# A change to a kernel

A Trainium2 kernel in raw Bass. Each change is traced through the code before it is run; then its result is given, and at the end why.

## The inputs

From the reference program:

~~~python
kernel_name = 'mk_metaformer_d1_conv_nchw256_0f2dba'
_drawn_inputs = setup_inputs
def setup_inputs(seed: int = 0):
    np.random.seed(seed)
    _w = jnp.asarray
    def _rec_inputs():
        import jax
        import jax.numpy as jnp
        _gk = jax.random.key(seed)
        x = -0.0009896 + 1 * jax.random.normal(jax.random.fold_in(_gk, 1), (2, 256, 56, 56), jnp.float32)
        return x
    x = _rec_inputs()
    def _L0_conv_setup():
        import jax, jax.numpy as jnp
        import numpy as np
        K = 7
        NH = 8
        def _window_start(L, k):
            i = jnp.arange(L)
            return jnp.clip(i - k // 2, 0, L - k)
        key = jax.random.key(seed)
        ks = jax.random.split(key, 5)
        B, C, H, W = (2, 256, 56, 56)
        return {'x': jax.random.normal(ks[0], (B, C, H, W), dtype=jnp.float32), 'w_qkv': jax.random.normal(ks[1], (3 * C, C), dtype=jnp.float32) * 0.02, 'b_qkv': jnp.zeros((3 * C,), dtype=jnp.float32), 'rpb': jax.random.normal(ks[2], (NH, 2 * K - 1, 2 * K - 1), dtype=jnp.float32) * 0.02, 'w_proj': jax.random.normal(ks[3], (C, C), dtype=jnp.float32) * 0.02, 'b_proj': jnp.zeros((C,), dtype=jnp.float32)}
    _L0_conv_all = _L0_conv_setup()
    _L0_conv_in = {k: v for k, v in _L0_conv_all.items() if k in ('w_qkv', 'b_qkv', 'rpb', 'w_proj', 'b_proj', )}
    del _L0_conv_all
    def _L0_ffn_setup():
        import jax, jax.numpy as jnp
        import numpy as np
        TOP_K = 2
        key = jax.random.key(seed)
        ks = jax.random.split(key, 4)
        B, L, D, H, E = (8, 4096, 256, 1024, 8)
        s = 0.02
        return {'x': jax.random.normal(ks[0], (B, L, D), jnp.float32), 'Wg': jax.random.normal(ks[1], (D, E), jnp.float32) * s, 'bg': jnp.zeros((E,), jnp.float32), 'W1': jax.random.normal(ks[2], (E, D, H), jnp.float32) * s, 'b1': jnp.zeros((E, H), jnp.float32), 'W2': jax.random.normal(ks[3], (E, H, D), jnp.float32) * s, 'b2': jnp.zeros((E, D), jnp.float32)}
    _L0_ffn_all = _L0_ffn_setup()
    _L0_ffn_in = {k: v for k, v in _L0_ffn_all.items() if k in ('Wg', 'bg', 'W1', 'b1', 'W2', 'b2', )}
    del _L0_ffn_all
    return {
        "x": x,
        "L0_conv_w_qkv": _L0_conv_in["w_qkv"],
        "L0_conv_b_qkv": _L0_conv_in["b_qkv"],
        "L0_conv_rpb": _L0_conv_in["rpb"],
        "L0_conv_w_proj": _L0_conv_in["w_proj"],
        "L0_conv_b_proj": _L0_conv_in["b_proj"],
        "L0_ffn_Wg": _L0_ffn_in["Wg"],
        "L0_ffn_bg": _L0_ffn_in["bg"],
        "L0_ffn_W1": _L0_ffn_in["W1"],
        "L0_ffn_b1": _L0_ffn_in["b1"],
        "L0_ffn_W2": _L0_ffn_in["W2"],
        "L0_ffn_b2": _L0_ffn_in["b2"],
    }
def setup_inputs(seed=0):
    import zlib
    import numpy as np
    out = dict(_drawn_inputs(seed))
    spreads = {'L0_conv_b_qkv': (0.0, 0.1),
     'L0_conv_b_proj': (0.0, 0.1),
     'L0_ffn_bg': (0.0, 0.1),
     'L0_ffn_b1': (0.0, 0.307),
     'L0_ffn_b2': (0.0, 0.1)}
    factors = {'L0_conv_w_qkv': 3.096, 'L0_conv_rpb': 28.237}
    for name, (base, spread) in spreads.items():
        noise = np.random.default_rng([zlib.crc32(name.encode()), seed]).standard_normal(out[name].shape)
        drawn = base * np.exp(spread * noise) if base else spread * noise
        out[name] = jnp.asarray(drawn.astype(out[name].dtype))
    for name, factor in factors.items():
        out[name] = (out[name] * factor).astype(out[name].dtype)
    return out
~~~

## The kernel

This version passes the check below. Parts that the changes do not touch are left out, as marked.

~~~python
import concourse.bass as bass
from concourse import mybir
from contextlib import ExitStack
F32 = mybir.dt.float32
F16 = mybir.dt.float16
BF16 = mybir.dt.bfloat16
I32 = mybir.dt.int32
U32 = mybir.dt.uint32
ALU = mybir.AluOpType
ACT = mybir.ActivationFunctionType
AX = mybir.AxisListType
B, C, H, W = 2, 256, 56, 56
TOKENS = B * H * W
KC = C // 128
NH, HD, WIN = 8, 32, 7
HALF = WIN // 2
QR, QC = 8, 8
TQ = QR * QC
QT = 112
HP = NH // 2
VW = 4 * HD + 2
VROW = HP * VW
KR, KCOL = QR + WIN - 1, QC + WIN - 1
KEYS = KR * KCOL
BANDS = H // QR
COLS = W // QC
BAND = QR * W
# ... lines 28 to 35 stand in the diff
PAD_R, PAD_C = BIAS_R + QR - 1, BIAS_C + QC - 1
RPB = 2 * WIN - 1
E, FH = 8, 1024
HC = FH // 128
ST = 256
CHOICES = 2 * TOKENS
NT = (CHOICES + E * (ST - 1)) // ST
SLOTS = NT * ST
CAP = TOKENS + ST
# ... lines 45 to 48 left out
WSCALE = 64.0
EW = KC * FH
WCH = EW // 2
MAXT = (TOKENS + ST - 1) // ST
BLK = 2 * TPG
def row_offset(r):
    return 0 if r == 0 else (-2 * HALF if r == BANDS - 1 else -HALF)
def key_col(t):
    return min(max(QC * t - HALF, 0), W - KCOL)
def split_on_act(act, w_in, hi):
    act.activation(hi, w_in, ACT.Copy, scale=WSCALE)
    return act.activation(w_in, w_in, ACT.Copy, scale=WSCALE)
def stage_a(nc, x, wqkv, bqk, bv, rpb, w1, ident, rpb_pad, rpb_cols, qk_hi, qk_lo, v_rows, bias, w1s):
    with ExitStack() as c:
        def sb(name, shape, dt):
            return c.enter_context(nc.sbuf_tensor(name, shape, dt))
        def sem(name):
            return c.enter_context(nc.semaphore(name))
# ... lines 67 to 84 left out
        v_sb = sb("a_v", [QT, 2, TPG * HP, VW], F16)
# ... lines 86 to 121 left out
        def by_row(t2):
            return t2.rearrange("p (r t w) -> p r t w", r=QR, t=COLS)
        def by_tile(buf, s, m):
            return buf[:, s, m, :].rearrange("p (r w t) -> p r t w", r=QR, t=COLS) if m < 2 else by_row(buf[:, s, m, :])
        def w1_part(n, e, s):
            return w1s[:, bass.ds(e, 1), n, s * WCH:(s + 1) * WCH].rearrange("p a n -> p (a n)")
        with nc.Block() as block:
            @block.sync
            def _(sp):
                def load(s, tok):
                    sp.dma_start(xg[:, s], x[bass.ds(tok, BAND), :].rearrange("(t p) c -> p t c", p=QT)
                                 ).then_inc(x_in[s], 16)
                def load_w1(s, e):
                    sp.dma_start(w1_in[:, s], w1[:, bass.ds(e, 1), s * WCH:(s + 1) * WCH
                                                 ].rearrange("p a n -> p (a n)")).then_inc(w1_ld[s], 16)
                def step(s, tok, e, left):
# ... lines 138 to 145 left out
                    sp.dma_start(qk_hi[:, :, bass.ds(tok, BAND)], o_hi[:, s]).then_inc(stored_hi[s], 16)
                    sp.dma_start(qk_lo[:, :, bass.ds(tok, BAND)], o_lo[:, s]).then_inc(stored_lo[s], 16)
                    sp.wait_ge(v_out, s + 1)
                    sp.dma_start(v_rows[bass.ds(tok, BAND), :].rearrange("(t p) c -> p t c", p=QT),
                                 v_sb[:, s].rearrange("p (t h) d -> p t (h d)", t=TPG)).then_inc(stored_v[s], 16)
                load(0, 0)
                sp.dma_start(id_a[:, :], ident).then_inc(ident_in, 16)
# ... lines 153 to 177 left out
            def _(dve):
# ... lines 179 to 193 left out
                def scale(s):
# ... lines 195 to 207 left out
                def step(s, last):
# ... lines 209 to 212 left out
                    for m in range(4):
                        dve.wait_ge(qh_ok, m + 1)
                        b = b_qk[:, m:m + 1]
                        if m < 2:
                            for t in range(COLS):
                                low = dve.scalar_tensor_tensor(
# ... lines 219 to 221 left out
                                    ALU.add, ALU.subtract)
                        else:
                            low = dve.scalar_tensor_tensor(o_lo[:, s, m, :], ps_q[:, m, 0:BAND], b, o_hi[:, s, m, :],
                                                           ALU.add, ALU.subtract)
                        if m == 0 and not last:
                            scale(1 - s)
# ... lines 228 to 235 left out
                    for t in range(0, TPG, 2):
                        dve.wait_ge(v_ok, t // 2 + 1)
                        add = dve.tensor_tensor(v_f[:, s, t:t + 2, :],
                                                ps_v[0:QT, t // 2, :].rearrange("p (t c) -> p t c", t=2),
                                                b_v[:, :].rearrange("p (a c) -> p a c", a=1).to_broadcast([QT, 2, C]),
                                                ALU.add)
                        add.then_inc(vf_ok if t else v_read, 1)
# ... lines 243 to 247 left out
                scale(0)
# ... lines 249 to 262 left out
            def _(act):
# ... lines 264 to 266 left out
                def roots(s):
                    act.wait_ge(var_ok, 1)
                    act.sem_inc(var_ok, -1)
                    act.activation(sd[:, s, :], st2[:, s, :, 1], ACT.Sqrt, bias=eps[:, :]).then_inc(sd_ok, 1)
# ... lines 271 to 278 left out
                def step(s, e, last):
# ... lines 280 to 283 left out
                    for m in range(4):
                        act.wait_ge(q_ok, m + 1)
                        act.activation(by_tile(o_hi, s, m), by_row(ps_q[:, m, 0:BAND]), ACT.Identity,
                                       bias=b_qk[:, m:m + 1]).then_inc(qh_ok, 1)
# ... lines 288 to 295 left out
                    act.copy(v_sb[:, s, :, 0:2 * HD], v_f[:, s].rearrange("p t (h d) -> p (t h) d", h=HP)
# ... lines 297 to 311 left out
            def _(pool):
                def split_w1(s, e, first):
                    pool.wait_ge(w1_hi, 1)
                    pool.sem_inc(w1_hi, -1)
                    for a, b in ((0, 128), (128, WCH)):
                        low = pool.tensor_tensor(w1_part(1, e, s)[:, a:b], w1_in[:, s, a:b], w1_part(0, e, s)[:, a:b],
                                                 ALU.subtract)
                        if a == 0 and not first:
# ... lines 320 to 323 left out
                pool.dma_start(pad[:, QR - 1:QR - 1 + RPB, QC - 1:QC - 1 + RPB], rpb).then_inc(pad_in, 16)
# ... lines 325 to 327 left out
                for j in range(QC):
                    pool.dma_start(rpb_cols[j], rpb_pad[:, :, QC - 1 - j:QC - 1 - j + BIAS_C]).then_inc(pad_in, 16)
                for s in range(2):
                    split_w1(s, 0, True)
                pool.wait_ge(pad_in, 32 + 16 * QC)
                for i in range(QR):
                    for h in range(2):
                        pool.dma_start(bias[h * TQ + i * QC:h * TQ + (i + 1) * QC],
                                       rpb_cols[:, h * HP:(h + 1) * HP, QR - 1 - i:QR - 1 - i + BIAS_R, :]
                                       ).then_inc(pad_in, 16)
                with pool.Fori(0, GROUPS // 2) as i:
                    for s in range(2):
                        pool.wait_ge(vh_ok, 1)
                        pool.sem_inc(vh_ok, -1)
                        pool.tensor_tensor(v_sb[:, s, :, 2 * HD + 2:VW],
                                           v_f[:, s].rearrange("p t (h d) -> p (t h) d", h=HP),
                                           v_sb[:, s, :, 0:2 * HD], ALU.subtract).then_inc(v_out, 1)
                        split_w1(s, i + 1, False)
                pool.wait_ge(pad_in, 32 + 16 * QC + 32 * QR)
            @block.tensor
            def _(pe):
# ... lines 349 to 358 left out
                def step(s, last):
                    pe.wait_ge(xt_ok, 1)
                    pe.sem_inc(xt_ok, -1)
                    for m in range(4):
                        for n in range(3 * KC):
                            (w, xx), k = parts[n % 3], n // 3
                            mm = pe.matmul(ps_q[:, m, 0:BAND], w[:, k, m * 128:(m + 1) * 128], xx[:, s, k, :],
# ... lines 366 to 369 left out
                    for t in range(TPG):
                        if last and t % 2 == 0:
                            pe.wait_ge(v_read, GROUPS - 1 + t // 2)
                        for n in range(3 * KC):
                            (w, xx), k = parts[n % 3], n // 3
                            mm = pe.matmul(ps_v[0:QT, t // 2, (t % 2) * C:(t % 2 + 1) * C],
                                           xx[:, s, k, t * QT:(t + 1) * QT], w[:, k, 2 * C:3 * C],
# ... lines 377 to 386 left out
def stage_b(nc, qk_hi, qk_lo, v_rows, bias, q_mask, k_mask, ident16, attn):
    with ExitStack() as c:
        def sb(name, shape, dt):
            return c.enter_context(nc.sbuf_tensor(name, shape, dt))
        def sem(name):
            return c.enter_context(nc.semaphore(name))
        K2 = 2 * KEYS
        LANES = 2 * TQ
        PVW = 2 * HD + 2
        id_b = sb("b_ident", [128, 128], F16)
        q_st1 = sb("b_q1", [128, 2, HP, 2, BAND], F16)
        q_st2 = sb("b_q2", [96, 2, HP, 2, BAND], F16)
        k_st1 = sb("b_k1", [128, 2, HP, KR * W], F16)
        k_st2 = sb("b_k2", [96, 2, HP, KR * W], F16)
        v_st = sb("b_v", [CK, COLS, 2, VROW], F16)
# ... lines 402 to 407 stand in the diff
        ps_s = c.enter_context(nc.psum_tensor("b_ps_s", [128, 4, 512], F32))
        ps_p = c.enter_context(nc.psum_tensor("b_ps_p", [128, 2, 1024], F16))
        ps_o = c.enter_context(nc.psum_tensor("b_ps_o", [128, 2, 512], F32))
        ident_in = sem("b_ident_in")
        q_mask_in = sem("b_q_mask_in")
# ... lines 413 to 418 stand in the diff
        p_ok = sem("b_p_ok")
        hi_ok = sem("b_hi_ok")
        lo_ok = sem("b_lo_ok")
        t_ok = sem("b_t_ok")
        pt_ok = sem("b_pt_ok")
        o_ok = sem("b_o_ok")
        norm = sem("b_norm")
        scaled = sem("b_scaled")
        o_free = sem("b_o_free")
# ... lines 428 to 434 stand in the diff
        SPS = COLS * SPT
        STEPS = TP * SPT
        CAST_LAG, READ_LAG, T_LAG, EVAC_LAG, V_LAG = 1, 4, 4, 4, 6
        NORM_LAG, FREE_LAG = 8, 9
        def earlier(k, lag, first):
# ... lines 440 to 445 stand in the diff
                sp.dma_start(id_b[:, :], ident16).then_inc(ident_in, 16)
                k_rows = ((k_st1, 0, 0, qk_hi), (k_st1, 32, 0, qk_lo), (k_st1, 64, 1, qk_hi),
                          (k_st1, 96, 1, qk_lo), (k_st2, 0, 0, qk_hi), (k_st2, 32, 1, qk_hi))
                q_rows = ((q_st1, 0, 0, qk_hi), (q_st1, 32, 0, qk_hi), (q_st1, 64, 1, qk_hi),
                          (q_st1, 96, 1, qk_hi), (q_st2, 0, 0, qk_lo), (q_st2, 32, 1, qk_lo))
                def load_k(s, r0, rows):
                    for dst, row, h, src in rows:
                        sp.dma_start(dst[row:row + 32, s, :, :],
                                     src[:, 2 + h, bass.ds(s * H * W + r0 * W, KR * W)].rearrange("(h d) n -> d h n", d=HD)
                                     ).then_inc(band_in[s], 16)
                def load_q(s, r, rows):
                    for dst, row, h, src in rows:
                        sp.dma_start(dst[row:row + 32, s, :, h, :],
                                     src[:, h, bass.ds(s * H * W + r * BAND, BAND)].rearrange("(h d) n -> d h n", d=HD)
                                     ).then_inc(band_in[s], 16)
                def load_mask(s, r):
                    cls = 0 if r == 0 else (2 if r == BANDS - 1 else 1)
                    sp.dma_start(k_st2[64:96, s], k_mask[cls].rearrange("p (a n) -> p a n", a=1
                                                                       ).to_broadcast([32, HP, KR * W])
                                 ).then_inc(band_in[s], 16)
                def load_part(s, r, r0, part):
                    if part in (0, 1):
                        load_k(s, r0, k_rows[3 * part:3 * part + 3])
                    elif part in (2, 3):
                        load_q(s, r, q_rows[3 * part - 6:3 * part - 3])
                    elif isinstance(r, int):
                        load_mask(s, r)
                    else:
# ... lines 474 to 489 stand in the diff
                                load_v(1, t, r0)
                            elif r_next is not None:
                                load_v(0, t, r0_next)
                            if r_next is not None and 1 <= t <= 5:
                                if t == 1:
                                    sp.wait_ge(qk_used, s + 1)
                                load_part(s, r_next, r0_next, t - 1)
                    if r_next is not None:
                        sp.sem_inc(qk_used, -2)
                    sp.sem_inc(o_out, -TP)
                for part in (0, 1, 4):
                    load_part(0, 0, 0, part)
                sp.wait_ge(q_clear, 2)
                for part in (2, 3):
                    load_part(0, 0, 0, part)
                for s in range(2):
                    sp.dma_start(q_st2[64:96, s].rearrange("p a h n -> p (a h) n"),
                                 q_mask.rearrange("p (a n) -> p a n", a=1).to_broadcast([32, 2 * HP, BAND])
                                 ).then_inc(q_mask_in, 16)
                for t in range(COLS):
# ... lines 510 to 512 left out
                pair(0, 0, 1, QR - HALF)
                with sp.Fori(1, BANDS - 2) as r:
                    pair(r, r * QR - HALF, r + 1, (r + 1) * QR - HALF)
                pair(BANDS - 2, (BANDS - 2) * QR - HALF, BANDS - 1, H - KR)
                pair(BANDS - 1, H - KR, None, None)
            @block.tensor
            def _(pe):
# ... lines 520 to 523 left out
                def scores(j):
                    s, t = j // SPS, j // SPT % COLS
                    if j % SPS == 0:
                        pe.wait_ge(band_in[s], 13 * 16)
                        pe.sem_inc(band_in[s], -13 * 16)
                    for u in range(2):
                        hp = 2 * (j % SPT) + u
                        for rows, q, k in ((128, q_st1, k_st1), (96, q_st2, k_st2)):
# ... lines 532 to 538 stand in the diff
                def transposes(j):
                    for u in range(2):
                        for half in range(2):
                            for n in range(2):
                                m = 4 * u + 2 * half + n
                                last = pe.transpose(ps_p[:, j % 2, m * LANES:(m + 1) * LANES],
                                                    p16[:, j % 4, half * K2 + u * KEYS + n * CK:][:, 0:128], id_b[:, :])
                    last.then_inc(t_ok, 1)
                def values(j, signal=None):
                    n = j // SPT
                    t = n % COLS
                    if j % SPT == 0:
                        pe.wait_ge(o_free, 1)
                        pe.sem_inc(o_free, -1)
                        pe.wait_ge(v_in[t], 32)
                        pe.sem_inc(v_in[t], -32)
                    for u in range(2):
                        hp = 2 * (j % SPT) + u
                        terms = [(m, half, part) for m in range(2) for half, part in ((0, 0), (0, 1), (1, 0))]
                        for i, (m, half, part) in enumerate(terms):
                            width = 2 * HD if part else PVW
                            at = hp * VW + part * PVW
                            last = pe.matmul(ps_o[:, n % 2, hp * PVW:hp * PVW + width], pt_sb[:, j % 4, 4 * u + 2 * half + m, :],
                                             v_st[:, t, m, at:at + width], start=i == 0, stop=i == len(terms) - 1)
# ... lines 563 to 566 left out
                def pair(first, last):
                    used = {q: 0 for q in (lo_ok, pt_ok)}
                    def take(q):
                        used[q] += 1
                        pe.wait_ge(q, used[q])
                    for k in range(STEPS + (V_LAG if last else 0)):
                        tr, va = (earlier(k, lag, first) for lag in (T_LAG, V_LAG))
                        if tr is not None and tr < STEPS:
                            take(lo_ok)
                        band_done = scores(k) if k < STEPS else False
                        if va is not None:
                            take(pt_ok)
                        if tr is not None and tr < STEPS:
                            transposes(tr)
                        if va is not None:
                            values(va, qk_used if band_done else None)
                    for q, n in used.items():
                        pe.sem_inc(q, -n)
                pair(True, False)
                with pe.Fori(1, BANDS - 1):
                    pair(False, False)
                pair(False, True)
            @block.vector
# ... lines 590 to 607 stand in the diff
                        dve.wait_ge(q, used[q])
                    def cast(j):
                        used[p_ok] += 2
                        dve.wait_ge(p_ok, used[p_ok])
                        dve.tensor_copy(p16[:, j % 4, 0:K2], s_sb[:, j % 4, :]).then_inc(hi_ok, 1)
                    def heads(n):
                        return ps_o[:, n % 2, 0:HP * PVW].rearrange("p (a d) -> p a d", d=PVW)
                    def invert(n):
                        take(o_ok)
                        dve.reciprocal(inv[:, n % 2, :], heads(n)[:, :, 2 * HD]).then_inc(norm, 1)
                    def normalise(n):
                        dve.wait_ge(stored[n % COLS], 32)
                        dve.sem_inc(stored[n % COLS], -32)
                        take(norm)
                        for h in range(2):
                            lanes = slice(h * TQ, (h + 1) * TQ)
                            done = dve.tensor_tensor(
                                o_sb[lanes, n % COLS], heads(n)[lanes, :, h * HD:(h + 1) * HD],
                                inv[lanes, n % 2, :].rearrange("p (a b) -> p a b", b=1).to_broadcast([TQ, HP, HD]),
                                ALU.mult)
                        done.then_inc(scaled, 1)
                    def release():
                        take(scaled)
                        dve.sem_inc(o_out, 1)
# ... lines 632 to 642 stand in the diff
                        if ca is not None and ca < STEPS:
                            cast(ca)
                        if n is not None:
                            normalise(n)
# ... lines 647 to 656 stand in the diff
            def _(act):
                def exponential(j, u):
                    act.wait_ge(m_ok, 2 * j + u + 1)
                    p = s_sb[:, j % 4, u * KEYS:(u + 1) * KEYS]
                    act.activation(p, p, ACT.Exp, bias=neg_max[:, j % 4, u:u + 1], scale=-1.0).then_inc(p_ok, 1)
                def pair(first, last):
                    used = 0
                    for k in range(STEPS + (EVAC_LAG if last else 0)):
                        if k < STEPS:
                            for u in range(2):
                                exponential(k, u)
                        ev = earlier(k, EVAC_LAG, first)
                        if ev is not None and ev < STEPS:
                            used += 1
                            act.wait_ge(t_ok, used)
                            act.copy(pt_sb[:, ev % 4, :, :].rearrange("p m q -> p (m q)").bitcast(I32),
                                     ps_p[0:CK, ev % 2, :].bitcast(I32)).then_inc(pt_ok, 1)
                    act.sem_inc(m_ok, -2 * STEPS)
                    act.sem_inc(t_ok, -used)
                pair(True, False)
                with act.Fori(1, BANDS - 1):
                    pair(False, False)
                pair(False, True)
# ... lines 680 to 685 stand in the diff
                        j = earlier(k, CAST_LAG, first)
                        if j is not None and j < STEPS:
                            used += 1
                            pool.wait_ge(hi_ok, used)
                            pool.tensor_tensor(p16[:, j % 4, K2:2 * K2], s_sb[:, j % 4, :], p16[:, j % 4, 0:K2],
                                               ALU.subtract).then_inc(lo_ok, 1)
                    pool.sem_inc(hi_ok, -used)
                pair(True, False)
                with pool.Fori(1, BANDS - 1):
                    pair(False, False)
                pair(False, True)
def stage_c(nc, x, attn, wproj, bproj, wg, bg, ident, w2, consts, tri, tok_no, x1_out, slots_dram, spare, carry, w2s):
    with ExitStack() as c:
        def sb(name, shape, dt):
            return c.enter_context(nc.sbuf_tensor(name, shape, dt))
        def sem(name):
            return c.enter_context(nc.semaphore(name))
# ... lines 703 to 716 left out
        at = sb("c_at", [128, KC, BAND], F32)
# ... lines 718 to 780 left out
        def rows(t, tok):
            return t[bass.ds(tok, BAND), :].rearrange("(t p) c -> p t c", p=QT)
        def w2_part(n, e, s):
            return w2s[:, bass.ds(e, 1), n, s * WCH:(s + 1) * WCH].rearrange("p a n -> p (a n)")
        with nc.Block() as block:
            @block.sync
            def _(sp):
                def load(s, tok):
                    sp.dma_start(a_sb[:, s], rows(attn, tok)).then_inc(a_in[s], 16)
                    sp.dma_start(x_sb[:, s], rows(x, tok)).then_inc(x_in[s], 16)
                def load_w2(s, e):
                    sp.dma_start(w_in[:, s], w2[:, bass.ds(e, 1), s * WCH:(s + 1) * WCH
                                                ].rearrange("p a n -> p (a n)")).then_inc(w2_ld[s], 16)
                def step(s, tok, e, last):
                    sp.wait_ge(x1_ok, s + 1)
                    sp.dma_start(rows(x1_out, tok), x1[:, s]).then_inc(st_x1[s], 16)
# ... lines 797 to 802 left out
                for dst, src in ((w_p[:, :, :], wproj), (w_g[:, :, :], wg), (id_c[:, :], ident)):
                    sp.dma_start(dst, src).then_inc(w_ld_c, 16)
                sp.dma_start(b_p[:, :], bproj.to_broadcast([QT, C])).then_inc(bp_in, 16)
                sp.dma_start(b_g[:, :], bg.to_broadcast([QT, E])).then_inc(k_in, 16)
                sp.dma_start(cf[:, :], consts[0:QT, :]).then_inc(k_in, 16)
                sp.dma_start(tok_sb[:, :], tok_no).then_inc(k_in, 16)
                sp.dma_start(tri_sb[:, :, :], tri).then_inc(tri_in, 16)
# ... lines 810 to 814 left out
                sp.dma_start(x1_out[TOKENS:TOKENS + ST, :], x[0:ST, :]).then_inc(spare_in, 16)
# ... lines 816 to 826 left out
            def _(pe):
# ... lines 828 to 839 left out
                def project():
                    pe.wait_ge(a_ev, 1)
                    pe.sem_inc(a_ev, -1)
                    for t in range(TPG):
                        for k in range(KC):
                            last = pe.matmul(ps_p[0:QT, t // 2, (t % 2) * C:(t % 2 + 1) * C],
                                             at[:, k, t * QT:(t + 1) * QT], w_p[:, k, :], start=k == 0, stop=k == KC - 1)
# ... lines 847 to 869 left out
                def step(s, first, last):
# ... lines 871 to 875 left out
                    if not first:
# ... lines 877 to 889 left out
            def _(act):
# ... lines 891 to 895 left out
                def roots(s):
                    act.wait_ge(var_ok, 1)
                    act.sem_inc(var_ok, -1)
                    act.activation(sd[:, s, :], st2[:, s, :, 1], ACT.Sqrt, bias=eps[:, :]).then_inc(sd_ok, 1)
# ... lines 900 to 907 left out
                def step(s, e, last):
                    if not last:
                        take(at[:, :, :], ps_a[:, :, 0:BAND], a_tr, a_ev)
# ... lines 911 to 915 left out
                take(at[:, :, :], ps_a[:, :, 0:BAND], a_tr, a_ev)
# ... lines 917 to 925 left out
            def _(pool):
                pool.wait_ge(bp_in, 16)
                pool.wait_ge(k_in, 48)
                def add_bias(s):
                    pool.wait_ge(x_in[s], 16)
                    pool.sem_inc(x_in[s], -16)
                    pool.tensor_tensor(x_sb[:, s], x_sb[:, s], b_p[:, :].rearrange("p (a c) -> p a c", a=1
                                                                                 ).to_broadcast([QT, TPG, C]), ALU.add
# ... lines 934 to 947 left out
                def send(s):
# ... lines 949 to 952 left out
                    for t in range(TPG):
                        for k in range(2):
                            b = 2 * t + k
                            pool.indirect_dma_start(out=slots_dram, out_offset=bass.IndirectOffsetOnAxis(
                                ap=slot[:, s, b:b + 1], axis=0), in_=xs[:, s, t, :], in_offset=None
                                                    ).then_inc(sent[s], 16)
                def step(s, sends, first, last):
# ... lines 960 to 963 left out
                    if not first:
# ... lines 965 to 980 left out
            def _(dve):
# ... lines 982 to 989 left out
                def residual_and_norm(s):
# ... lines 991 to 996 left out
                    dve.tensor_tensor(x1[:, s].rearrange("p (b t) c -> p b (t c)", b=2), ps_p[0:QT, :, :],
                                      x_sb[:, s].rearrange("p (b t) c -> p b (t c)", b=2), ALU.add).then_inc(stat, 1)
# ... lines 999 to 1038 left out
                def place(s, tile):
# ... lines 1040 to 1052 left out
                    dve.tensor_scalar(den[:, :], ex[:, :], 1.0, None, ALU.add).then_inc(step_ok, 1)
# ... lines 1054 to 1068 left out
                    dve.tensor_tensor(xs_f[:, s, :, TAIL + 1:TAIL + 1 + E], pairs[:, :, 0, :], pairs[:, :, 1, :],
                                      ALU.add).then_inc(row_ok, 1)
# ... lines 1071 to 1100 left out
def tables():
    import numpy as np
    p = np.arange(128)[:, None]
    route = [np.arange(E)[None] + 0 * p, CAP * np.arange(E)[None] + 0 * p, np.e + np.zeros((128, TPG))]
    tiles = [CAP * np.arange(E + 1), np.arange(NT), ST * np.arange(MAXT)]
    tri = np.zeros((QT, 2, QT), np.float32)
# ... lines 1107 to 1111 left out
    return (np.concatenate(route, 1).astype(np.float32), np.concatenate(tiles)[None].astype(np.float32), tri,
            spare, tok_no.astype(np.int32))
C_CONSTS = 2 * E + TPG
T_CONSTS = E + 1 + NT + MAXT
def stage_e(nc, slots_dram, spare, out, w1s, w2s, b1, b2, ident16, tiles, carry):
    with ExitStack() as c:
        def sb(name, shape, dt):
            return c.enter_context(nc.sbuf_tensor(name, shape, dt))
        def sem(name):
            return c.enter_context(nc.semaphore(name))
# ... lines 1122 to 1131 left out
        first = sb("e_first", [1, E + 1], F32)
# ... lines 1133 to 1176 left out
        with nc.Block() as block:
            @block.sync
            def _(sp):
                def load(j, n):
                    row = sp.value_load(row_no[0:1, bass.ds(n, 1)], min_val=0, max_val=ROWS - ST)
                    sp.dma_start(xg[:, j], slots_dram[bass.ds(row, ST), :].rearrange("(h p) c -> p h c", p=128)
                                 ).then_inc(xg_in[j], 16)
                sp.dma_start(tc[:, :], tiles).then_inc(t_in, 16)
# ... lines 1185 to 1189 left out
                for e in range(E // 2):
                    row = sp.value_load(pad_no[0:1, e:e + 1], min_val=0, max_val=ROWS - ST)
                    sp.dma_start(slots_dram[bass.ds(row, ST), :], spare).then_inc(pad_in, 16)
# ... lines 1193 to 1202 left out
            def _(pool):
                def send(j, n):
# ... lines 1205 to 1211 left out
                    for h in range(2):
                        pool.indirect_dma_start(out=out, out_offset=bass.IndirectOffsetOnAxis(
                            ap=xg[:, j, h, TAIL:TAIL + 1], axis=0), in_=y_sb[:, s, h, :], in_offset=None,
                            compute_op=ALU.add).then_inc(y_done, 16)
# ... lines 1216 to 1222 left out
            def _(pe):
# ... lines 1224 to 1232 left out
                def up(m, e, first):
# ... lines 1234 to 1236 left out
                    for hc in range(HC):
                        if not first or hc >= 4:
                            pe.wait_ge(gs_ok, hc - 3 + (0 if first else HC))
                        n = 0
                        for k in range(KC):
                            for w, p in ((0, 0), (0, 1), (1, 0)):
                                a = k * FH + hc * 128
                                mm = pe.matmul(ps_h[:, hc % 4, 0:ST],
                                               w1s[:, bass.ds(e, 1), w, a:a + 128].rearrange("p a n -> p (a n)"),
# ... lines 1246 to 1248 left out
                    if not first:
                        pe.sem_inc(gs_ok, -HC)
                def down(m, e):
                    s = m % 2
                    for h in range(2):
                        n = 0
                        for hc in range(HC):
                            for g, w in ((g_hi, 0), (g_hi, 1), (g_lo, 0)):
                                a = hc * C
                                mm = pe.matmul(ps_y[:, s, h * C:(h + 1) * C], g[:, s, hc, h * 128:(h + 1) * 128],
                                               w2s[:, bass.ds(e, 1), w, a:a + C].rearrange("p a n -> p (a n)"),
# ... lines 1260 to 1262 left out
                def expert(n):
                    return pe.value_load(tile_expert[0:1, bass.ds(n, 1)], min_val=0, max_val=E - 1)
# ... lines 1265 to 1282 left out
            def _(act):
                act.wait_ge(pad_ok, 1)
                for e in range(E // 2, E):
                    row = act.value_load(pad_no[0:1, e:e + 1], min_val=0, max_val=ROWS - ST)
                    act.dma_start(slots_dram[bass.ds(row, ST), :], spare).then_inc(pad_in, 16)
                act.wait_ge(b1_in, 16)
                act.wait_ge(tab_ok, 1)
                with act.Fori(0, NT // 2) as i:
                    for j in range(2):
                        e = act.value_load(tile_expert[0:1, bass.ds(2 * i + j, 1)], min_val=0, max_val=E - 1)
                        for hc in range(HC):
                            act.wait_ge(h_ok, j * HC + hc + 1)
                            act.activation(gf[:, hc % 4, :], ps_h[:, hc % 4, 0:ST], ACT.Gelu,
                                           bias=b1_sb[:, bass.ds(e * HC + hc, 1)], scale=1.0 / WSCALE).then_inc(g_ok, 1)
                    act.sem_inc(h_ok, -2 * HC)
            @block.vector
            def _(dve):
# ... lines 1300 to 1312 left out
                link(dve.tensor_reduce(n_t[:, :], fill[:, :, :], AX.X, ALU.add))
                link(dve.tensor_tensor_scan(n_end[:, 1:E + 1], ones[:, :], n_t[:, :], 0.0, ALU.mult, ALU.add))
                link(dve.scalar_tensor_tensor(first[:, :], n_end[:, :], -float(ST), at_expert, ALU.mult, ALU.add))
# ... lines 1316 to 1318 left out
                link(dve.tensor_reduce(expert_f[:, :], past[:, :, 0:E - 1], AX.X, ALU.add))
                link(dve.tensor_copy(tile_expert[:, :], expert_f[:, :]))
                link(dve.tensor_tensor(jump[:, :], first[:, 1:E + 1], first[:, 0:E], ALU.subtract))
# ... lines 1322 to 1324 left out
                link(dve.tensor_reduce(start[:, :], move[:, :, :], AX.X, ALU.add))
                dve.scalar_tensor_tensor(row_no[:, :], tile_no, float(ST), start[:, :], ALU.mult, ALU.add
# ... lines 1327 to 1343 left out
                def take_y(j, n, begins):
                    s = j % 2
                    e = dve.value_load(tile_expert[0:1, bass.ds(n, 1)], min_val=0, max_val=E - 1)
# ... lines 1347 to 1351 left out
                    dve.scalar_tensor_tensor(y_f[:, s], ps_y[:, s, :].rearrange("p (h c) -> p h c", h=2),
                                             1.0 / WSCALE, b2_sb[:, bass.ds(e, 1), :].to_broadcast([128, 2, C]),
                                             ALU.mult, ALU.add).then_inc(yf_ok, 1)
                    dve.wait_ge(yf_ok, 1)
                    dve.sem_inc(yf_ok, -1)
                    for h in range(2):
                        last = dve.tensor_scalar(y_sb[:, s, h, :], y_f[:, s, h, :],
                                                 xg_f[:, j, h, bass.ds(e + (TAIL + 1), 1)], None, ALU.mult)
# ... lines 1360 to 1378 left out
def col_windows(q):
    s = min(max(q - HALF, 0), W - WIN)
    return s, s + WIN
def masks():
    import numpy as np
    q = np.zeros((32, QR, W), np.float16)
    for i in range(QR):
        q[i, i, :] = 1
    for w in range(W):
        q[QR + w % MODC, :, w] = 1
    k = np.full((3, 32, KR, W), NEG, np.float16)
    for cls, r in enumerate((0, 1, BANDS - 1)):
        r0 = QR * r + row_offset(r)
        for i in range(QR):
            s = min(max(QR * r + i - HALF, 0), H - WIN) - r0
            k[cls, i, s:s + WIN, :] = 0
    for w in range(W):
        a, b = col_windows(w)
        k[:, QR + w % MODC, :, a:b] = 0
    return q.reshape(32, QR, COLS, QC).transpose(0, 1, 3, 2).reshape(32, BAND), k.reshape(3, 32, KR * W)
def program(nc, t, out):
    def scratch(name, shape, dt):
        return nc.dram_tensor(name, shape, dt, kind="Internal").ap()
    qk_hi = scratch("qk_hi", [128, 4, TOKENS], F16)
    qk_lo = scratch("qk_lo", [128, 4, TOKENS], F16)
    v_rows = scratch("v_rows", [TOKENS, VROW], F16)
    rpb_pad = scratch("rpb_pad", [NH, PAD_R, PAD_C], F32)
    rpb_cols = scratch("rpb_cols", [QC, NH, PAD_R, BIAS_C], F32)
    attn = scratch("attn", [TOKENS, C], F32)
    slots = scratch("slots", [ROWS, ROW], I32)
    with ExitStack() as c:
        w1s = c.enter_context(nc.sbuf_tensor("w1s", [128, E, 2, EW], F16))
        with nc.sbuf_tensor("bias", [2 * TQ, HP, BIAS_R, BIAS_C], F32) as bias:
            stage_a(nc, t["x"], t["wqkv"], t["bqk"], t["bv"], t["rpb"], t["w1"], t["ident"], rpb_pad, rpb_cols,
                    qk_hi, qk_lo, v_rows, bias, w1s)
# ... lines 1414 to 1420 stand in the diff
    import ml_dtypes
# ... lines 1422 to 1433 stand in the diff
        "rpb": inputs["L0_conv_rpb"],
        "wproj": inputs["L0_conv_w_proj"].T.reshape(KC, 128, C).transpose(1, 0, 2),
        "bproj": inputs["L0_conv_b_proj"].reshape(1, C),
        "wg": inputs["L0_ffn_Wg"].reshape(KC, 128, E).transpose(1, 0, 2),
        "bg": inputs["L0_ffn_bg"].reshape(1, E),
        "w1": inputs["L0_ffn_W1"].reshape(E, KC, 128, FH).transpose(2, 0, 1, 3).reshape(128, E, EW),
        "b1": inputs["L0_ffn_b1"].reshape(E * HC, 128).T,
        "w2": inputs["L0_ffn_W2"].reshape(E, HC, 128, C).transpose(2, 0, 1, 3).reshape(128, E, EW),
        "b2": inputs["L0_ffn_b2"].reshape(1, E * C),
        "ident": np.eye(128, dtype=np.float32),
        "ident16": np.eye(128, dtype=np.float16),
        "q_mask": q_mask,
        "k_mask": k_mask,
        "route": route,
        "tiles": tiles,
        "tri": tri.astype(ml_dtypes.bfloat16),
        "spare": spare,
        "tok_no": tok_no,
    }
    arrays = {f"in_{n}": np.ascontiguousarray(a) for n, a in arrays.items()}
    nc = bacc.Bacc("TRN2", target_bir_lowering=False, num_devices=1, dynamic_dma_scratch_size=4096)
    t = {n[3:]: nc.dram_tensor(n, a.shape, mybir.dt.from_np(a.dtype), kind="ExternalInput").ap()
         for n, a in arrays.items()}
# ... lines 1457 to 1460 stand in the diff
~~~

## The check

Each version is built for the chip and then run in the instruction-level simulator with its race detector on. The run must end, and the outputs must be finite and agree with the reference within bounds. A version can fail by a data race, a semaphore race, a deadlock, NaN or inf, wrong values, a read of memory that it has not written, or a refusal by the build. The simulator fills memory that was never written with NaN and refuses most reads of bytes that still belong to an earlier tile. The race detector takes semaphore waits and drains, with what follows from them, as order. Queue order serves between TensorE's matmuls and transposes, except in the row-tile case below; on another engine it does not order a compute instruction's write after an earlier compute instruction's read, whatever the distance. It also counts as data races, when nothing orders them, two engines on one PSUM bank and 32-partition quadrant, reads included; two matmuls from different row tiles of one tiling mode into one bank and quadrant; and two Pool instructions in which different Q7 cores both read or both write the same 16 partitions, the cores being counted from each operand's start partition. A wait on an engine's compute instruction covers its earlier compute instructions. Most reads of SBUF or PSUM bytes last written under another tensor's name are refused, padding included.

## Change 1, to the kernel above

~~~diff
--- before.py
+++ after.py
@@ -28,8 +28,8 @@
 GROUPS = TOKENS // BAND
 TPG = BAND // QT
 TILES = TOKENS // QT
-KC_ROWS = KR // 2
-CK = KC_ROWS * KCOL
+HCOL = KCOL // 2
+CK = KR * HCOL
 MODC = 24
 NEG = -30000.0
 BIAS_R, BIAS_C = KR + HALF * 2, KCOL + HALF * 2
@@ -402,6 +402,7 @@
         s_sb = sb("b_s", [LANES, 4, K2], F32)
         p16 = sb("b_p16", [LANES, 4, 2 * K2 + 32], F16)
         pt_sb = sb("b_pt", [CK, 4, 8, LANES], F16)
+        table = sb("b_table", [LANES, 3, 3, HP, KEYS], F32)
         neg_max = sb("b_neg_max", [LANES, 4, 2], F32)
         inv = sb("b_inv", [LANES, 2, HP], F32)
         o_sb = sb("b_o", [LANES, COLS, HP, HD], F32)
@@ -413,6 +414,8 @@
         band_in = [sem(f"b_band_in{i}") for i in range(2)]
         v_in = [sem(f"b_v_in{i}") for i in range(COLS)]
         clear = sem("b_clear")
+        first_ok = sem("b_first_ok")
+        table_ok = sem("b_table_ok")
         q_clear = sem("b_q_clear")
         s_ok = sem("b_s_ok")
         m_ok = sem("b_m_ok")
@@ -428,7 +431,7 @@
         o_out = sem("b_o_out")
         qk_used = sem("b_qk_used")
         stored = [sem(f"b_stored{i}") for i in range(COLS)]
-        grid = attn.rearrange("(b h w) c -> b h w c", b=B, h=H)
+        tiles = attn.rearrange("(b n q) c -> b n q c", b=B, q=TQ)
         v_grid = v_rows.rearrange("(b h w) c -> b h w c", b=B, h=H)
         TP = 2 * COLS
         SPT = HP // 2
@@ -440,6 +443,15 @@
             return k - lag if k >= lag else (None if first else k - lag + STEPS)
         def tile_of(j):
             return j // SPT if j is not None and j < STEPS and j % SPT == 0 else None
+        def spread_bias(engine, r_cls):
+            y = row_offset((0, 1, BANDS - 1)[r_cls]) + WIN - 1
+            for t_cls, t in enumerate((0, 1, COLS - 1)):
+                xx = key_col(t) - t * QC + WIN - 1
+                for hp in range(HP):
+                    last = engine.tensor_copy(
+                        table[:, r_cls, t_cls, hp, :].rearrange("p (a r w) -> p a r w", a=2, r=KR),
+                        bias[:, hp, y:y + KR, xx:xx + KCOL].rearrange("p r (a w) -> p a r w", a=2))
+            return last
         with nc.Block() as block:
             @block.sync
             def _(sp):
@@ -474,16 +486,16 @@
                         sp.sem_inc(band_in[s], 16)
                 def load_v(s, t, r0):
                     for j in range(2):
-                        sp.dma_start(v_st[:, t, j, :],
-                                     v_grid[s, bass.ds(r0 + j * KC_ROWS, KC_ROWS), key_col(t):key_col(t) + KCOL, :]
-                                     ).then_inc(v_in[t], 16)
+                        at = key_col(t) + j * HCOL
+                        sp.dma_start(v_st[:, t, j, :], v_grid[s, bass.ds(r0, KR), at:at + HCOL, :]).then_inc(v_in[t], 16)
                 def pair(r, r0, r_next, r0_next):
                     for s in range(2):
                         for t in range(COLS):
                             n = s * COLS + t
                             sp.wait_ge(o_out, n + 1)
                             for h in range(2):
-                                sp.dma_start(grid[s, bass.ds(r * QR, QR), t * QC:(t + 1) * QC, h * 128:(h + 1) * 128],
+                                sp.dma_start(tiles[s, bass.ds(r * COLS + t, 1), :, h * 128:(h + 1) * 128
+                                                   ].rearrange("a q c -> (a q) c"),
                                              o_sb[h * TQ:(h + 1) * TQ, t].rearrange("p a d -> p (a d)")
                                              ).then_inc(stored[t], 16)
                             if s == 0:
@@ -532,7 +544,8 @@
                             mm = pe.matmul(ps_s[:, j % 4, u * KEYS:(u + 1) * KEYS],
                                            q[0:rows, s, hp].rearrange("p h (q t) -> p t (h q)", t=COLS)[:, t, :],
                                            k[0:rows, s, hp, :].rearrange("p (r w) -> p r w", w=W
-                                                                         )[:, :, key_col(t):key_col(t) + KCOL],
+                                                                         )[:, :, key_col(t):key_col(t) + KCOL
+                                                                           ].rearrange("p r (a w) -> p a r w", a=2),
                                            start=q is q_st1, stop=q is q_st2)
                     mm.then_inc(s_ok, 1)
                     return j % SPS == SPS - 1
@@ -590,18 +603,19 @@
             def _(dve):
                 dve.memset(q_st1[:, :, :, :, :].rearrange("p s a h n -> p (s a h n)").bitcast(F32), 0.0).then_inc(q_clear, 1)
                 dve.memset(p16[:, :, :].rearrange("p a n -> p (a n)").bitcast(F32), 0.0).then_inc(clear, 1)
-                def bias_and_max(j, u, off):
+                spread_bias(dve, 0).then_inc(first_ok, 1)
+                dve.wait_ge(first_ok, 1)
+                def bias_and_max(j, u, r_cls):
                     t, hp = j // SPT % COLS, 2 * (j % SPT) + u
-                    y, xx = off + WIN - 1, key_col(t) - t * QC + WIN - 1
+                    t_cls = 0 if t == 0 else (2 if t == COLS - 1 else 1)
                     dve.wait_ge(s_ok, j + 1)
                     dve.tensor_tensor_reduce(
-                        out=s_sb[:, j % 4, u * KEYS:(u + 1) * KEYS].rearrange("p (r w) -> p r w", w=KCOL),
-                        in0=ps_s[:, j % 4, u * KEYS:(u + 1) * KEYS].rearrange("p (r w) -> p r w", w=KCOL),
-                        in1=bias[:, hp, y:y + KR, xx:xx + KCOL], scale=-1.0, scalar=3.0e38, op0=ALU.add, op1=ALU.min,
+                        out=s_sb[:, j % 4, u * KEYS:(u + 1) * KEYS], in0=ps_s[:, j % 4, u * KEYS:(u + 1) * KEYS],
+                        in1=table[:, r_cls, t_cls, hp, :], scale=-1.0, scalar=3.0e38, op0=ALU.add, op1=ALU.min,
                         accum_out=neg_max[:, j % 4, u:u + 1]).then_inc(m_ok, 1)
                 for t in range(COLS):
                     dve.sem_inc(stored[t], 32)
-                def pair(off, first, last):
+                def pair(r_cls, first, last):
                     used = {q: 0 for q in (p_ok, o_ok, norm, scaled)}
                     def take(q):
                         used[q] += 1
@@ -632,11 +646,11 @@
                         dve.sem_inc(o_free, 1)
                     for k in range(STEPS + (FREE_LAG + 1 if last else 0)):
                         if k < STEPS:
-                            bias_and_max(k, 0, off)
+                            bias_and_max(k, 0, r_cls)
                         if tile_of(earlier(k, FREE_LAG, first)) is not None:
                             release()
                         if k < STEPS:
-                            bias_and_max(k, 1, off)
+                            bias_and_max(k, 1, r_cls)
                         n, ca = tile_of(earlier(k, NORM_LAG, first)), earlier(k, CAST_LAG, first)
                         if n is not None:
                             invert(n)
@@ -647,10 +661,11 @@
                     used[s_ok] = STEPS
                     for q, n in used.items():
                         dve.sem_inc(q, -n)
-                pair(row_offset(0), True, False)
+                pair(0, True, False)
+                dve.wait_ge(table_ok, 1)
                 with dve.Fori(1, BANDS - 1):
-                    pair(row_offset(1), False, False)
-                pair(row_offset(BANDS - 1), False, True)
+                    pair(1, False, False)
+                pair(2, False, True)
                 for t in range(COLS):
                     dve.wait_ge(stored[t], 32)
             @block.scalar
@@ -680,6 +695,8 @@
             @block.gpsimd
             def _(pool):
                 pool.memset(q_st2[:, :, :, :, :].rearrange("p s a h n -> p (s a h n)").bitcast(F32), 0.0).then_inc(q_clear, 1)
+                spread_bias(pool, 1)
+                spread_bias(pool, 2).then_inc(table_ok, 1)
                 def pair(first, last):
                     used = 0
                     for k in range(STEPS + (CAST_LAG if last else 0)):
@@ -1414,7 +1431,7 @@
             stage_b(nc, qk_hi, qk_lo, v_rows, bias, t["q_mask"], t["k_mask"], t["ident16"], attn)
         w2s = c.enter_context(nc.sbuf_tensor("w2s", [128, E, 2, EW], F16))
         carry = c.enter_context(nc.sbuf_tensor("carry", [QT, E], F32))
-        stage_c(nc, t["x"], attn, t["wproj"], t["bproj"], t["wg"], t["bg"], t["ident"], t["w2"], t["route"], t["tri"],
+        stage_c(nc, t["x_tiles"], attn, t["wproj"], t["bproj"], t["wg"], t["bg"], t["ident"], t["w2"], t["route"], t["tri"],
                 t["tok_no"], out, slots, t["spare"], carry, w2s)
         stage_e(nc, slots, t["spare"], out, w1s, w2s, t["b1"], t["b2"], t["ident16"], t["tiles"], carry)
 def kernel(**inputs):
@@ -1422,12 +1439,14 @@
     import numpy as np
     import concourse.bacc as bacc
     from concourse.bass_utils import run_bass_kernel_spmd as run
+    rows = np.transpose(inputs["x"], (0, 2, 3, 1))
     q_mask, k_mask = masks()
     paired = 2 * C + np.arange(C).reshape(2, HP, HD).transpose(1, 0, 2).reshape(-1)
     order = np.concatenate([np.arange(2 * C), paired])
     route, tiles, tri, spare, tok_no = tables()
     arrays = {
-        "x": np.transpose(inputs["x"], (0, 2, 3, 1)).reshape(TOKENS, C),
+        "x": rows.reshape(TOKENS, C),
+        "x_tiles": rows.reshape(B, BANDS, QR, COLS, QC, C).transpose(0, 1, 3, 2, 4, 5).reshape(TOKENS, C),
         "wqkv": inputs["L0_conv_w_qkv"][order].T.reshape(KC, 128, 3 * C).transpose(1, 0, 2),
         "bqk": inputs["L0_conv_b_qkv"][:2 * C].reshape(4, 128).T,
         "bv": inputs["L0_conv_b_qkv"][order][2 * C:].reshape(1, C),
@@ -1457,4 +1476,5 @@
     out = nc.dram_tensor("out", [TOKENS + ST, C], F32, kind="ExternalOutput").ap()
     program(nc, t, out)
     got = run(nc, [arrays], core_ids=[0]).results[0]["out"]
-    return np.ascontiguousarray(np.transpose(got[:TOKENS].reshape(B, H, W, C), (0, 3, 1, 2)))
+    got = got[:TOKENS].reshape(B, BANDS, COLS, QR, QC, C).transpose(0, 5, 1, 3, 2, 4)
+    return np.ascontiguousarray(got.reshape(B, C, H, W))
~~~

### Trace

1. Hunks in order.
 - Constants: `HCOL = 7`, and `CK = KR * HCOL` = 14·7 = 98 (was 7·14 = 98).
 - `table`: new SBUF tensor [128, 3, 3, 4, 196] F32. New semaphores `first_ok` and `table_ok`.
 - `grid` is replaced by `tiles`, a view of `attn`.
 - `spread_bias`: 12 `tensor_copy` per row class, from `bias` to `table`.
 - `load_v`: 14 rows × 7 columns per half. The store goes to tile-ordered rows.
 - `scores`: moving operand reordered to (a r w).
 - DVE: class 0 is spread, `bias_and_max` reads `table`, `pair` takes `r_cls`. Pool spreads classes 1 and 2.
 - Stage C takes `x_tiles`; the host adds that input and un-permutes the result.

2. Space. Bytes per partition:
 - Outside stage B: `w1s` 8·2·2048·2 = 65536, `bias` 4·20·20·4 = 6400.
 - Stage B: `id_b` 256, `q_st1` and `q_st2` 14336 each, `k_st1` and `k_st2` 12544 each, `v_st` 7·2·520·2 = 14560, `s_sb` 6272, `p16` 4·816·2 = 6528, `pt_sb` 8192, `table` 9·4·196·4 = 28224, `neg_max` and `inv` 64 together, `o_sb` 3584.
 - Stage B sums to 121440; with the outer 71936 the total is 193376. The Trainium skill's SBUF page gives about 208 KiB usable (212992) with a 16 KiB scratch; here the scratch is 4096. At least 19 KiB is left.

3. `spread_bias` indices.
 - Row classes: `row_offset(0)=0` gives y=6, band 1 gives −3+6=3, band 6 gives −6+6=0. The largest slice end is 6+14=20, which is `BIAS_R`.
 - Column classes: t=0 gives xx=0−0+6=6. t=1 gives 5−8+6=3. t=6 gives key_col=min(45,42)=42 and 42−48+6=0. The end 20 equals `BIAS_C`.
 - Is t=1 valid for t=2..5? key_col(t)=8t−3, at most 37, so unclamped, and xx=3 each time. `t_cls = 0 if t == 0 else (2 if t == COLS - 1 else 1)` matches.
 - The source is partition plus (2, 14, 7) with steps 7, 20, 1; the destination is a split contiguous run. Both are SBUF, partitions start at 0, so the copy suits DVE and Pool alike.

4. Who writes `table` before DVE reads it?
 - Class 0: `spread_bias(dve, 0).then_inc(first_ok, 1)` is on the twelfth copy, followed by `dve.wait_ge(first_ok, 1)`. A wait on the last instruction covers the earlier eleven. Without it a same-engine read after write would be unsafe by the VectorE page; here the wait closes it.
 - Classes 1 and 2: Pool's 24 copies, `table_ok` on the last. DVE has `dve.wait_ge(table_ok, 1)` before the Fori, and `pair(0, True, False)` reads class 0 only. The Fori covers bands 1..5 with class 1; the final pair is band 6 with class 2.
 - `table` has no later writer, so there is no write-after-read to order.

5. Who wrote `bias`, and does Pool's new read of it race? Pool's own DMAs fill it in stage A, and `pool.wait_ge(pad_in, 32 + 16 * QC + 32 * QR)` ends that engine's program, so Pool has waited for all of them itself. DVE read `bias` in the old code across the block end and still does. Pool and DVE both reading is no race. The two Pool neighbours, the 96-partition memset and the 128-partition copies, start at partition 0, so each core keeps its own 16 partitions, and they write different tensors.

6. Could the added waits hang?
 - Pool's copies depend on nothing in stage B. Pool then runs `pair`, needing `hi_ok` from DVE's `cast`, which DVE reaches in its first pair.
 - DVE needs `table_ok` only after that pair, and Pool signals it before its own first pair. In the meantime `lo_ok` comes late but comes; no cycle forms.
 - Each new semaphore has one increment and one wait, outside loops, never decremented. Do they meet a stage C semaphore on the same number? `ident_in` and `q_clear` also have no decrement in the printed lines; how the builder recycles semaphores is not printed and is not guessed at.

7. Key order through the chain.
 - Scores: column a·98 + r·7 + w of `ps_s` is key (r, 7a+w), from `rearrange("p r (a w) -> p a r w", a=2)`. The moving operand has 2·14·7 = 196 elements in partition plus three free dims (steps 7, 56, 1). The output stays a 196-wide run: u=0 at 0..195, u=1 at 196..391, inside one 512-column bank. The old operand had two free dims. The operand layout on the SBUF page is 4-D, so three free steps fit. Both accumulating matmuls use the same expression, so start and stop address the same columns.
 - The mask rows in `k_st2` go through the same view, so they are permuted with the keys.
 - Bias: `table` uses (a r w) too. `in0`, `in1` and `out` are all [128, 196].
 - Transposes: n·CK picks half a=n. The largest end of the 128-wide slice is 392+196+98+128 = 814, inside 816.
 - Values: `v_st[:, t, m]` holds half j=m, partition r·7+w, from a [14, 7, 520] source. This agrees for every m.

8. `load_v` bounds and shape. t=6, j=1: at=42+7=49, end 56=W. Rows: the last r0 is H−KR=42, end 56. Elements: 14·7·520 = 98·520. The source runs are now 7·520 long, 14 of them, against 7 of 14·520 before; the destination expression `v_st[:, t, j, :]` is unchanged. Each DMA still adds 16, two give the 32 that `pe.wait_ge(v_in[t], 32)` takes.

9. Store.
 - `tiles[s, bass.ds(r * COLS + t, 1), :, ...]`: n=49 per image, q=64. r=0,t=0 gives tile 0; r=3,t=2 gives 23; r=6,t=6 gives 48, the last. The merge "(a q)" has a=1 with step 64·256, equal to 64 times q's step, so it is legal with a register offset.
 - Source lanes h·64+q with q=i·8+j: `bias` is filled at `h * TQ + i * QC`, and `q_mask` is in the same (i, j, t) order. Each tile is a distinct 64-row range, so no DRAM overlap. Two stores add 32 to `stored[t]`, as the waits expect.

10. Does stage C add the right residual? Its row b·3136 + (r·7+t)·64 + i·8+j must be the same token in `attn` and in `x`. Host: reshape (B, BANDS, QR, COLS, QC, C), transpose (0,1,3,2,4,5) gives B, BANDS, COLS, QR, QC, C: equal. Both are read by `rows(t, tok)` in runs of 448 = 7 tiles, a whole band. Routing fills slots by row, and `tok_no` carries row numbers, so the scatter returns to the same permuted row. `CAP = TOKENS + ST` gives each expert room for every token, so a new order drops none. The spare rows take `x[0:ST]`, finite either way.

11. Host end. `got` reshaped (B, BANDS, COLS, QR, QC, C), transposed (0,5,1,3,2,4), gives B, C, BANDS, QR, COLS, QC, then B, C, H, W: the inverse. `in_x_tiles` with `n[3:]` gives key `x_tiles`. Stage A keeps `t["x"]` in row order, which its `by_row` views and the k and v grids need.

12. Leftovers of the rename. `off` and `KC_ROWS` have no use left in the printed stage B: `bias_and_max(k, 0, r_cls)` and `(k, 1, r_cls)` are both converted, and the three `pair` calls pass 0, 1, 2.

13. Weighing. The riskiest new access is DVE's read of `table` class 1, written by another engine; `dve.wait_ge(table_ok, 1)` closes it. The permutations agree at every stage traced. Residual doubt lies in the builder's acceptance of the three-free-dim moving operand and in semaphore reuse. The forecast is a pass.

Verdict before the run: it passes the check (chance of passing: 88 in 100).

### Result

The version passed the check. It also gave the right result on a Trainium2 chip.

## Why change 1 passed

A near version failed with a semaphore race:

~~~text
SemaphoreRace: DVE (I-4028) increments semaphore 149:b_q_clear from 2 to 3 and is not ordered after SP (I-947)'s wait for it >= 2, which can be met by Pool (I-5512) (incremented it to 1) and also by this update: on hardware the wait may pass after either.
~~~

From that version to this one:

~~~diff
--- before.py
+++ after.py
@@ -415,4 +415,5 @@
         v_in = [sem(f"b_v_in{i}") for i in range(COLS)]
         clear = sem("b_clear")
+        first_ok = sem("b_first_ok")
         table_ok = sem("b_table_ok")
         q_clear = sem("b_q_clear")
@@ -603,6 +604,6 @@
                 dve.memset(q_st1[:, :, :, :, :].rearrange("p s a h n -> p (s a h n)").bitcast(F32), 0.0).then_inc(q_clear, 1)
                 dve.memset(p16[:, :, :].rearrange("p a n -> p (a n)").bitcast(F32), 0.0).then_inc(clear, 1)
-                spread_bias(dve, 0).then_inc(q_clear, 1)
-                dve.wait_ge(q_clear, 3)
+                spread_bias(dve, 0).then_inc(first_ok, 1)
+                dve.wait_ge(first_ok, 1)
                 def bias_and_max(j, u, r_cls):
                     t, hp = j // SPT % COLS, 2 * (j % SPT) + u
~~~

The place most easily broken is the start of the DVE program, where `spread_bias(dve, 0)` writes the class 0 rows of `table` that `bias_and_max` then reads. By the Trainium skill's VectorE page, a same-engine read after write is not made safe by the DRAIN after each op; a semaphore between the two makes it safe. The version has `.then_inc(first_ok, 1)` on the last copy and `dve.wait_ge(first_ok, 1)`; that wait covers the earlier copies.

The near version used `q_clear` for the same job. Two memsets raise it: DVE's on `q_st1` and Pool's on `q_st2`. SP reads their sum with `sp.wait_ge(q_clear, 2)`. With the extra increment there are three, and any two satisfy that wait: DVE's memset and its spread reach 2 with Pool's memset unfinished. SP could then load `q_st2` rows that the memset later zeroes. The message names this: DVE's step from 2 to 3 is not ordered after SP's wait, which Pool's increment or DVE's can meet. The rule: an increment that a wait does not count, but that can meet it in place of one that it counts, must be ordered after that wait or after the increments that it counts; the spread's increment is ordered neither after SP's wait nor after Pool's memset.

A separate `first_ok` leaves `q_clear` two increments, so 2 means both memsets are done. Across engines, `dve.wait_ge(table_ok, 1)` orders Pool's classes 1 and 2. The key order changes alike in `scores`, `table` and `load_v`.

The trace in hindsight. The forecast was right. Steps 4 and 6 decided it: step 4 ties class 0 to `first_ok`, and step 6 finds one increment and one wait for each new semaphore. Neither step says why `q_clear` could not carry the extra increment; that reason appears only in the near version's message. The recount agrees: 121440 + 71936 = 193376 bytes, the transpose slice ends at 814 of 816, and the last tile is 48. Two doubts are settled by the pass: the builder accepts the moving operand with three free dims, and semaphore reuse across stages did no harm here. Step 6 left semaphore reuse open because the builder's recycling is not printed.

To carry over. When a change adds an increment to an existing semaphore, list every wait on it and check whether another mix of increments can reach the waited value; if so, a separate semaphore, as here, keeps the count's meaning.
